# A change to a kernel

A Trainium2 kernel in raw Bass. Each change is traced through the code before it is run; then its result is given, and at the end why.

## The inputs

The reference program's inputs, by name, type and shape:

~~~text
L0_attn_x: float32 [2, 1024, 128]
L0_attn_wq: float32 [16, 64, 128]
L0_attn_wk: float32 [16, 64, 128]
L0_attn_wv: float32 [16, 64, 128]
L0_attn_wo: float32 [128, 1024]
L0_ffn_Wqkv: float32 [6, 128, 3072]
L0_ffn_q_scale: float32 [6, 64]
L0_ffn_k_scale: float32 [6, 64]
L0_ffn_Wo: float32 [6, 1024, 128]
L0_ffn_ln_g: float32 [6, 128]
L0_ffn_ln_b: float32 [6, 128]
L0_ffn_W1: float32 [6, 128, 682]
L0_ffn_b1: float32 [6, 682]
L0_ffn_W2: float32 [6, 341, 128]
L0_ffn_b2: float32 [6, 128]
L1_attn_norm_w: float32 [128]
L1_attn_Wq: float32 [128, 1024]
L1_attn_Wkv: float32 [128, 2048]
L1_attn_Wo: float32 [1024, 128]
L1_attn_q_gamma: float32 [16, 64]
L1_attn_k_gamma: float32 [16, 64]
L1_ffn_router_w: float32 [16, 128]
L1_ffn_bias: float32 [16]
L1_ffn_gate_w: float32 [16, 128, 128]
L1_ffn_up_w: float32 [16, 128, 128]
L1_ffn_down_w: float32 [16, 128, 128]
L1_ffn_sh_gate_w: float32 [128, 256]
L1_ffn_sh_up_w: float32 [128, 256]
L1_ffn_sh_down_w: float32 [256, 128]
~~~

## The kernel

This version passes the check below. Parts that the changes do not touch are left out, as marked.

~~~python
from contextlib import ExitStack
import numpy as np
import concourse.bass as bass
from concourse import mybir
from concourse.alu_op_type import AluOpType as ALU
F32 = mybir.dt.float32
F32R = mybir.dt.float32r
BF16 = mybir.dt.bfloat16
ACT = mybir.ActivationFunctionType
AX = mybir.AxisListType
P = 128
B, S, D = 2, 1024, 128
N = B * S
NT = N // P
H, DH = 16, 64
# ... lines 16 to 21 left out
CH = 512
# ... lines 23 to 32 left out
START = 4
def spread(ap, axis, n):
    a = ap.unsqueeze(axis)
    shape = list(a.shape)
    shape[axis] = n
    return a.broadcast_to(shape)
class Chain:
    def __init__(self, engine, sem, start=0):
        self.engine, self.sem, self.start, self.count = engine, sem, start, 0
    def link(self, instruction):
        instruction.then_inc(self.sem, 1)
        self.count += 1
        self.engine.wait_ge(self.sem, self.start + self.count)
# ... lines 46 to 54 left out
    def sb(name, shape, dt=F32):
        return ctx.enter_context(nc.sbuf_tensor(prefix + name, shape, dt))
# ... lines 57 to 68 left out
def load_and_norm(nc, m, d):
    with ExitStack() as ctx:
        sb, ps, sem = tensors(ctx, nc, "n0_")
# ... lines 72 to 84 left out
        def _(sp):
# ... lines 86 to 90 left out
            sp.dma_start(m.rot_base[:, :, :, :], d["rot_base"]).then_inc(const_in, 16)
# ... lines 92 to 95 left out
        def _(pool):
# ... lines 97 to 103 left out
            for b in range(B):
                nc.gpsimd.tensor_tensor(m.rot[:, b * 8:b * 8 + 8, :, :], m.rot_base[:, :, :, :],
                                        spread(m.rot_scale[:, :, :], 1, 8), ALU.mult).then_inc(zeros, 1)
# ... lines 107 to 110 left out
        def _(dve):
# ... lines 112 to 116 left out
            for t in range(NT):
                nc.vector.tensor_scalar(xn[:, t, :], m.x[:, t, :], mv[:, t, 0:1], rstd[:, t:t + 1],
                                        ALU.subtract, ALU.mult).then_inc(xn_ready, 1)
# ... lines 120 to 138 left out
def causal_attention(nc, m, d):
    TB = S // P
    STEPS = [(b, qi, e) for b in range(B) for qi in range(TB) for e in range(2)]
    NS = len(STEPS)
    PER_CHUNK = 8
# ... lines 144 to 149 left out
    with ExitStack() as ctx:
        sb, ps, sem = tensors(ctx, nc, "a0_")
# ... lines 152 to 166 left out
        names = ("w_in wo_in proj_ps q_ready k_ready v_ready s_ps max_done exp_done dchain norm_done t_ps "
                 "ev_act ev_dve pv_ps ot_ready wo_ps acc_done").split()
        (w_in, wo_in, proj_ps, q_ready, k_ready, v_ready, s_ps, max_done, exp_done, dchain, norm_done, t_ps,
# ... lines 170 to 175 left out
        def _(sp):
            with sp.Fori(0, PAIRS) as g:
                sp.wait_ge(proj_ps, START + g * 12)
                sp.dma_start(w[:, :, :], d["a_wqkv"][bass.ds(g, 1)].rearrange("g d x f -> (g d) x f")).then_inc(w_in, 16)
                sp.wait_ge(wo_ps, START + g * CHUNKS)
                sp.dma_start(wo[:, :], d["a_wo"][bass.ds(g, 1)].rearrange("g f d -> (g f) d")).then_inc(wo_in, 16)
        @block.tensor
        def _(pe):
# ... lines 184 to 207 left out
            def values(g, c):
                b, qc = c // 2, c % 2
                done = first_group[PER_CHUNK * (c + 1)]
                pe.wait_ge(ev_act, START + g * (NG // 2) + (done + 1) // 2)
                pe.wait_ge(ev_dve, START + g * (NG // 2) + done // 2)
# ... lines 213 to 220 left out
            def project(g, c):
                pe.wait_ge(ot_ready, START + g * CHUNKS + c + 1)
                pe.wait_ge(acc_done, START + g * CHUNKS + c)
                if c == 0:
                    pe.wait_ge(wo_in, START + (g + 1) * 16)
                nc.tensor.matmul(psW[:, :], wo[:, :], OT[:, :], start=True, stop=True).then_inc(wo_ps, 1)
            with pe.Fori(0, PAIRS) as g:
                pe.wait_ge(w_in, START + (g + 1) * 16)
                pe.wait_ge(exp_done, START + g * NS)
                for i in range(NCH):
                    for x in range(3):
# ... lines 232 to 243 left out
                        last.then_inc(proj_ps, 1)
# ... lines 245 to 259 left out
        def copy_out(engine, g, r, copy, done):
# ... lines 261 to 263 left out
            engine.wait_ge(t_ps, START + g * NG + r + 1)
            if c >= 2:
                engine.wait_ge(pv_ps, START + g * CHUNKS + c - 1)
            copy(probT[:, c % 2, e, k0:k0 + n, (qi % 4) * P:(qi % 4 + 1) * P],
                 psT[:, r % 2, 0:n * P].rearrange("p (k q) -> p k q", q=P)).then_inc(done, 1)
        @block.scalar
        def _(act):
            def copy(out, in_):
# ... lines 272 to 276 left out
            with act.Fori(0, PAIRS) as g:
                for i in range(NCH):
                    act.wait_ge(proj_ps, START + g * 12 + 3 * i + 1)
                    nc.scalar.activation(QT[:, i * CH:(i + 1) * CH], bank(3 * i), ACT.Copy, scale=DH ** -0.5)\
                        .then_inc(q_ready, 1)
                    act.wait_ge(proj_ps, START + g * 12 + 3 * i + 3)
                    nc.scalar.activation(V[:, 4 * i:4 * i + 4, :], bank(3 * i + 2).rearrange("p (t f) -> p t f", f=P),
                                         ACT.Copy).then_inc(v_ready, 1)
                for s in range(NS + 3):
                    if s % PER_CHUNK == 6 and s > PER_CHUNK:
                        heads_out(g, s // PER_CHUNK - 1)
                    if s >= 3:
                        for r in range(first_group[s - 3], first_group[s - 2]):
                            if r % 2 == 0:
                                copy_out(act, g, r, copy, ev_act)
# ... lines 292 to 300 left out
        def _(dve):
# ... lines 302 to 307 left out
            with dve.Fori(0, PAIRS) as g:
                for i in range(NCH):
                    dve.wait_ge(proj_ps, START + g * 12 + 3 * i + 2)
                    nc.vector.tensor_copy(KT[:, i * CH:(i + 1) * CH], bank(3 * i + 1)).then_inc(k_ready, 1)
                for s in range(NS + 3):
# ... lines 313 to 323 left out
                    if 1 <= s <= NS:
# ... lines 325 to 329 left out
                        nc.vector.tensor_scalar(prob[:, q, 0:keys], prob[:, q, 0:keys], rinv[:, q:q + 1], None,
                                                ALU.mult).then_inc(norm_done, 1)
                add_out(g, CHUNKS - 1)
def windowed_layers(nc, m, d):
    with ExitStack() as ctx:
        sb, ps, sem = tensors(ctx, nc, "b_")
        k = Memory()
        k.w_qkv = sb("w_qkv", [P, 3 * H * DH])
# ... lines 338 to 342 left out
        k.v = sb("v", [P, 2, 2, PAIRS * DH])
# ... lines 344 to 364 left out
class WindowAttention:
    NAMES = ("xs_ready v_ps k_ps q_ps sq_done rot_done ss_done khat_done v_ready win_even win_odd tr_ps tr_act s_ps "
# ... lines 367 to 369 left out
    def __init__(self, ctx, nc, k):
        sb, ps, sem = tensors(ctx, nc, "ba_")
        self.sems = [sem(name) for name in self.NAMES]
        (self.xs_ready, self.v_ps, self.k_ps, self.q_ps, self.sq_done, self.rot_done, self.ss_done, self.khat_done,
# ... lines 374 to 377 left out
    def emit(self, nc, m, d, k, layer):
        with ExitStack() as ctx:
            sb, ps, _ = tensors(ctx, nc, "bt_")
            W = H * DH
# ... lines 382 to 386 left out
            rn = sb("rn", [P, 2, H])
            hat = sb("hat", [P, 2, 2, W])
            QT = sb("QT", [P, PAIRS, P])
            win = sb("win", [P, 2, P // WIN, PAIRS * DH])
# ... lines 391 to 396 left out
            o = sb("o", [P, PAIRS, 2, DH])
# ... lines 398 to 415 left out
            def normed(engine, u, x):
                engine.tensor_tensor(hat[:, u, 1 - x, :].rearrange("p (hp e f) -> p e hp f", e=2, f=DH),
                                     t1[:, x, :].rearrange("p (e hp f) -> p e hp f", e=2, f=DH),
                                     spread(rn[:, x, :].rearrange("p (e hp) -> p e hp", e=2), 3, DH),
                                     ALU.mult).then_inc(s.khat_done, 1)
            block = ctx.enter_context(nc.Block())
            @block.sync
            def _(sp):
# ... lines 424 to 426 left out
                sp.dma_start(m.rot_scale[:, :, :], d["rot_scale"][bass.ds(layer + 1, 1)].rearrange("l a f -> (l a f)")
                             .partition_broadcast(P).rearrange("p (a f) -> p a f", f=DH)).then_inc(k.ffn_in, 16)
# ... lines 429 to 444 left out
            def _(pe):
                def project(n, u, what, first="v"):
                    ps_, third, done = {"v": (psA, 2, s.v_ps), "k": (psB, 1, s.k_ps), "q": (psA, 0, s.q_ps)}[what]
                    if what == first:
# ... lines 449 to 457 left out
                    last.then_inc(done, 1)
# ... lines 459 to 471 left out
                def hat_turn(dst, u, x, g):
                    transpose4(dst, lambda j: hat[:, u, x, (4 * g + j) * P:(4 * g + j + 1) * P])
                def scores(n, u):
                    pe.wait_ge(s.tr_act, START + layer * NACT + (4 if isinstance(n, int) and n == 0 else 2 + 8 * n))
# ... lines 476 to 490 left out
                def band_of(n):
                    b = m.band[:, bass.ds(n, 1), :] if not isinstance(n, int) else m.band[:, n:n + 1, :]
                    return b.broadcast_to([P, PAIRS, 2 * WIN])
                def values(n, u):
# ... lines 495 to 497 left out
                    for hp in range(PAIRS):
                        for e in range(2):
                            for w in range(P // WIN):
                                c = e * BANK + hp * DH
                                last = nc.tensor.matmul(
                                    psD[WIN * w:WIN * (w + 1), c:c + DH],
                                    probT[64 * e:64 * e + 64, hp, WIN * w:WIN * (w + 1)],
                                    win[64 * e:64 * e + 64, u, w, hp * DH:(hp + 1) * DH],
# ... lines 506 to 537 left out
                for n in range(2):
                    for what in "kvq":
                        project(n, n, what, first="k")
# ... lines 541 to 553 left out
            def _(act):
# ... lines 555 to 560 left out
                def square(n, what):
                    x = {"k": 0, "q": 1}[what]
                    act.wait_ge(s.k_ps if x == 0 else s.q_ps, START + base + n + 1)
                    if not isinstance(n, int):
                        act.wait_ge(s.ss_done, START + 2 * (base + n) + x - 1)
                    elif n == 1:
                        act.wait_ge(s.ss_done, START + 2 * base + x + 1)
# ... lines 568 to 615 left out
            def _(dve):
                def shift(n, u):
# ... lines 618 to 620 left out
                    nc.vector.tensor_scalar(xs[64:P, u, 0:1], m.xa[64:P, bass.ds(at, 1)],
                                            m.keep[64:P, bass.ds(n, 1)], None, ALU.mult).then_inc(s.xs_ready, 1)
                def rotate(n, u, what):
                    x = {"k": 0, "q": 1}[what]
                    src = (psB if x == 0 else psA)[:, :].rearrange("p (h c f) -> p h c f", c=2, f=DH // 2)
                    dve.wait_ge(s.sq_done, START + 2 * (base + n) + x + 1)
                    dve.wait_ge(s.khat_done, START + 2 * base + (2 * (n - 1) + x + 1 if not isinstance(n, int) or n >= 1
# ... lines 628 to 630 left out
                    cos = spread(table[:, a, :], 1, H)
                    sin = spread(table[:, a + 1, :].rearrange("p (c f) -> p c f", c=2), 1, H)
                    nc.vector.tensor_tensor(t1[:, x, :].rearrange("p (h f) -> p h f", f=DH),
                                            src.rearrange("p h c f -> p h (c f)"), cos, ALU.mult)
                    nc.vector.tensor_tensor(t2[:, x, :].rearrange("p (h c f) -> p h c f", c=2, f=DH // 2),
                                            src[:, :, ::-1, :], sin, ALU.mult).then_inc(s.rot_done, 1)
                def norms(n, what, link):
                    x = {"k": 0, "q": 1}[what]
                    link(n, nc.vector.tensor_reduce(ss[:, x, :], sq[:, x, :].rearrange("p (h f) -> p h f", f=DH), AX.X, ALU.add))
                    nc.vector.tensor_scalar(ss[:, x, :], ss[:, x, :], 1e-24, None, ALU.max).then_inc(s.ss_done, 1)
                def halo(n, u):
                    dve.wait_ge(s.tr_act, START + layer * NACT + 4 + 8 * n - 12)
                    dve.wait_ge(s.s_ps, START + base + n - 1)
                    nc.vector.tensor_scalar(k.KT[:, u, :, 0:WIN], k.KT[:, 1 - u, :, P:P + WIN],
                                            m.keep[:, bass.ds(n, 1)], None, ALU.mult).then_inc(s.halo_done, 1)
                def subtract_maximum(n, link):
# ... lines 647 to 650 left out
                    nc.vector.tensor_tensor(sc[:, :].rearrange("p (h j) -> p h j", j=2 * WIN), scores,
                                            spread(mx[:, :], 2, 2 * WIN), ALU.subtract).then_inc(s.sub_done, 1)
                def iteration(n, u, projecting, last):
# ... lines 654 to 669 left out
                    nc.vector.tensor_tensor(o[:, :, :, :].rearrange("p h e f -> p e h f"),
                                            psD[:, :].rearrange("p (e h f) -> p e h f", e=2, f=DH),
                                            spread(rr[:, :].rearrange("p (e h) -> p e h", e=2), 3, DH),
                                            ALU.mult).then_inc(s.norm_done, 1)
# ... lines 674 to 684 left out
                done = [0]
                def link0(n, ins):
                    ins.then_inc(s.dchain, 1)
                    done[0] += 1
                    dve.wait_ge(s.dchain, START + layer * (CPT * NT + 2) + done[0])
# ... lines 690 to 695 left out
                for x in range(2):
                    dve.wait_ge(s.pchain, START + 2 * (2 * base + x) + 2)
                    normed(nc.vector, 0, x)
# ... lines 699 to 703 left out
                nc.vector.tensor_scalar(k.KT[:, 1, :, 0:WIN], k.KT[:, 0, :, P:P + WIN], m.keep[:, 1:2], None,
                                        ALU.mult).then_inc(s.halo_done, 1)
# ... lines 706 to 712 left out
            def _(pool):
                def finish(n, u, what):
                    x = {"k": 0, "q": 1}[what]
                    count = 2 * (base + n) + x
                    pool.wait_ge(s.ss_done, START + count + 1)
                    nc.gpsimd.tensor_tensor(rn[:, x, :], ss[:, x, :], m.minus_half[:, 0:H], ALU.pow).then_inc(s.pchain, 1)
# ... lines 719 to 721 left out
                    if not isinstance(n, int):
                        pool.wait_ge(s.tr_ps, START + layer * NTURN + 4 + 9 * (n - 2))
                    normed(nc.gpsimd, u, x)
                for x in range(2):
                    pool.wait_ge(s.ss_done, START + 2 * base + x + 1)
                    nc.gpsimd.tensor_tensor(rn[:, x, :], ss[:, x, :], m.minus_half[:, 0:H], ALU.pow)\
# ... lines 728 to 734 left out
class GatedFfn:
    NAMES = "xs_ready f_ps stat_done rstd_done xn_ready b_ps xnT_ready ga_ps gelu_done h_done y_ps y_done rot_done dchain".split()
    def __init__(self, ctx, nc, k):
        sb, ps, sem = tensors(ctx, nc, "bf_")
# ... lines 739 to 741 left out
    def emit(self, nc, m, d, k, layer):
        with ExitStack() as ctx:
# ... lines 744 to 836 left out
            def _(dve):
                def shift(c):
                    first = c * CH + 1
# ... lines 840 to 842 left out
                    nc.vector.tensor_copy(xs[64:P, c % 2, skip:CH], m.xb[64:P, first - 1 + skip:first + CH - 1])
                    nc.vector.tensor_copy(xs[0:64, c % 2, :], m.xb[0:64, first:first + CH]).then_inc(s.xs_ready, 1)
# ... lines 845 to 856 left out
                def normalise(c):
# ... lines 858 to 860 left out
                    for t in range(T):
                        last = nc.vector.tensor_scalar(xn[:, t, :], psF[:, t * P:(t + 1) * P], mv[:, t, 0:1],
                                                       rstd[:, t:t + 1], ALU.subtract, ALU.mult)
                    last.then_inc(s.xn_ready, 1)
                def gated(c, i):
# ... lines 866 to 870 left out
                    nc.vector.scalar_tensor_tensor(out=h[0:width, c % 2, i, :], in0=psG[0:width, n % 2, 0, :],
                                                   scalar=k.cols[0:width, 3 + i:4 + i], in1=gel[0:width, n % 2, :],
                                                   op0=ALU.add, op1=ALU.mult).then_inc(s.h_done, 1)
# ... lines 874 to 900 left out
            def _(pool):
# ... lines 902 to 906 left out
                for b in range(B):
                    nc.gpsimd.tensor_tensor(m.rot[:, b * 8:b * 8 + 8, :, :], m.rot_base[:, :, :, :],
                                            spread(m.rot_scale[:, :, :], 1, 8), ALU.mult).then_inc(s.rot_done, 1)
def second_norm(nc, m, d):
    with ExitStack() as ctx:
        sb, ps, sem = tensors(ctx, nc, "n1_")
# ... lines 913 to 986 left out
        @block.gpsimd
        def _(pool):
            for i, out in enumerate((rstd, rrms)):
                pool.wait_ge(stat_done, i + 1)
                nc.gpsimd.tensor_tensor(out[:, :], eps_sum[:, :], m.minus_half[:, 0:NT], ALU.pow).then_inc(pow_done, 1)
        @block.vector
        def _(dve):
            chain = Chain(dve, dchain)
            v = nc.vector
            chain.link(v.tensor_tensor(m.branchT[:, :], m.branchT[:, :], m.xa[:, 1:1 + N], ALU.add))
            for c in range(NCH):
                dve.wait_ge(x_ps, T4 * (c + 1))
                tiles = slice(T4 * c, T4 * (c + 1))
                last = v.tensor_tensor(m.x[:, tiles, :], m.x[:, tiles, :],
                                       psX[:, c, :].rearrange("p (t f) -> p t f", f=D), ALU.add)
            chain.link(last)
            norm_statistics(nc, dve, chain.link, m.x, stats, mv, NT)
            v.tensor_scalar(eps_sum[:, :], mv[:, :, 1], LN_EPS, None, ALU.add).then_inc(stat_done, 1)
            dve.wait_ge(pow_done, 1)
            for t in range(NT):
                last = v.tensor_scalar(xn[:, t, :], m.x[:, t, :], mv[:, t, 0:1], rstd[:, t:t + 1],
                                       ALU.subtract, ALU.mult)
            last.then_inc(xn_ready, 1)
            dve.wait_ge(xn_ready, 1)
            chain.link(v.tensor_tensor(xr[:, :, :], xn[:, :, :], xn[:, :, :], ALU.mult))
            chain.link(v.tensor_reduce(ms[:, :], xr[:, :, :], AX.X, ALU.add))
            v.tensor_scalar(eps_sum[:, :], ms[:, :], 1.0 / D, RMS_EPS, ALU.mult, ALU.add).then_inc(stat_done, 1)
            dve.wait_ge(pow_done, 2)
            v.tensor_tensor(xr[:, :, :], xn[:, :, :], spread(rrms[:, :], 2, D), ALU.mult).then_inc(xn_ready, 1)
            def ranks(x, n):
                big = [P, NT, n, n]
                a = above[:, 0:NT * n * n].rearrange("p (t i j) -> p t i j", i=n, j=n)
                q = equal[:, 0:NT * n * n].rearrange("p (t i j) -> p t i j", i=n, j=n)
                mine, other = spread(x, 3, n), spread(x, 2, n)
                v.tensor_tensor(a, other, mine, ALU.is_gt)
                chain.link(v.tensor_tensor(q, other, mine, ALU.is_equal))
                chain.link(v.tensor_tensor(q, q, spread(lower[:, 0:n, 0:n], 1, NT), ALU.mult))
                chain.link(v.tensor_tensor(a, a, q, ALU.add))
                chain.link(v.tensor_reduce(rank[:, 0:NT * n].rearrange("p (t i) -> p t i", i=n), a, AX.X, ALU.add))
            dve.wait_ge(in_, 64)
            dve.wait_ge(score_done, 1)
            chain.link(v.tensor_tensor(s[:, :, :], score[:, :, :], spread(bias[:, :], 1, NT), ALU.add))
            by_pair = s[:, :, :].rearrange("p t (g c a) -> p (t g) c a", g=GROUPS, a=2)
            v.tensor_tensor(pair_max[:, :, :], by_pair[:, :, :, 0], by_pair[:, :, :, 1], ALU.max)
            chain.link(v.tensor_tensor(pair_min[:, :, :], by_pair[:, :, :, 0], by_pair[:, :, :, 1], ALU.min))
            v.tensor_tensor(top[:, :], pair_max[:, :, 0], pair_max[:, :, 1], ALU.max)
            v.tensor_tensor(second[:, :], pair_max[:, :, 0], pair_max[:, :, 1], ALU.min)
            chain.link(v.tensor_tensor(pair_min[:, :, 0], pair_min[:, :, 0], pair_min[:, :, 1], ALU.max))
            chain.link(v.tensor_tensor(second[:, :], second[:, :], pair_min[:, :, 0], ALU.max))
            chain.link(v.tensor_tensor(gscore[:, :, :].rearrange("p t g -> p (t g)"), top[:, :], second[:, :], ALU.add))
            ranks(gscore[:, :, :], GROUPS)
            rank_g = rank[:, 0:NT * GROUPS].rearrange("p (t i) -> p t i", i=GROUPS)
            chain.link(v.tensor_scalar(gsel[:, :, :], rank_g, float(TOP_GROUPS), None, ALU.is_lt))
            chain.link(v.tensor_scalar(gout[:, :, :], gsel[:, :, :], -1.0, None, ALU.add))
            by_group = masked[:, :, :].rearrange("p t (g c) -> p (t g) c", g=GROUPS)
            flat = gsel[:, :, :].rearrange("p t g -> p (t g)"), gout[:, :, :].rearrange("p t g -> p (t g)")
            chain.link(v.tensor_tensor(by_group, s[:, :, :].rearrange("p t (g c) -> p (t g) c", g=GROUPS),
                                       spread(flat[0], 2, E // GROUPS), ALU.mult))
            chain.link(v.tensor_tensor(by_group, by_group, spread(flat[1], 2, E // GROUPS), ALU.add))
            ranks(masked[:, :, :], E)
            chain.link(v.tensor_scalar(masked[:, :, :], rank[:, :].rearrange("p (t i) -> p t i", i=E), float(TOP_K),
                                       None, ALU.is_lt))
            chain.link(v.tensor_tensor(masked[:, :, :], masked[:, :, :], score[:, :, :], ALU.mult))
            chain.link(v.tensor_reduce(wsum[:, :], masked[:, :, :], AX.X, ALU.add))
            chain.link(v.tensor_scalar(wsum[:, :], wsum[:, :], 1e-20, None, ALU.add))
            chain.link(v.reciprocal(wsum[:, :], wsum[:, :]))
            chain.link(v.tensor_scalar(wsum[:, :], wsum[:, :], ROUTE_SCALE, None, ALU.mult))
            v.tensor_tensor(m.combine[:, 0:E, :].rearrange("p e t -> p t e"), masked[:, :, :],
                            spread(wsum[:, :], 2, E), ALU.mult)
            v.memset(m.combine[:, E:NE, :], 1.0)
def capped_attention(nc, m, d):
    TB = S // P
    NS = B * TB * 2
    NJ = NS // 2
    with ExitStack() as ctx:
        sb, ps, sem = tensors(ctx, nc, "c_")
        gamma = sb("gamma", [P, PAIRS + 1, 4])
        factor = sb("factor", [P, PAIRS + 1, 4])
        fac = sb("fac", [P, 4])
        w = sb("w", [P, 3 * P])
# ... lines 1067 to 1073 stand in the diff
        K_hi = sb("K_hi", [P, 2, N], F32R)
        K_lo = sb("K_lo", [P, 2, N], F32R)
        th = sb("th", [P, 4, S])
# ... lines 1077 to 1082 stand in the diff
        psO = ps("psO", [P, S])
        psL = ps("psL", [P, BANK])
        psW = ps("psW", [P, BANK])
        names = ("g_in w_in wo_in proj_ps raw_ready ss_done rn_done hat_done h_ps hi_done lo_done st_ps tanh_done "
                 "exp_done acc_done pv_ps sum_ps rec_done ot_ready wo_ps add_done dchain factor_done").split()
        (g_in, w_in, wo_in, proj_ps, raw_ready, ss_done, rn_done, hat_done, h_ps, hi_done, lo_done, st_ps, tanh_done,
         exp_done, acc_done, pv_ps, sum_ps, rec_done, ot_ready, wo_ps, add_done, dchain, factor_done) = sems = \
            [sem(name) for name in names]
        start_semaphores(nc, m, sems)
        block = ctx.enter_context(nc.Block())
        def prepared(g, b):
            return 2 * g + 1 + b, (1 - b) * TB
        EARLY = {2: [0, 1], 3: [4, 5]}
        LATE = {2: [2, 3], 3: [6, 7]}
        TURNS = [(0, 0), (0, 1), (1, 0), (1, 1)]
        SHIFT = 2
        @block.sync
        def _(sp):
            sp.dma_start(gamma[:, :, :], d["c_gamma"].rearrange("a p x -> p a x")).then_inc(g_in, 16)
            sp.dma_start(w[:, :], d["c_wqkv"][0].rearrange("d x f -> d (x f)")).then_inc(w_in, 16)
            with sp.Fori(0, PAIRS) as g:
                sp.wait_ge(wo_ps, START + g * 2 * B)
                sp.dma_start(wo[:, :], d["c_wo"][bass.ds(g, 1)].rearrange("g f d -> (g f) d")).then_inc(wo_in, 16)
                sp.wait_ge(proj_ps, START + (g + 1) * NT)
                sp.dma_start(w[:, :], d["c_wqkv"][bass.ds(g + 1, 1)].rearrange("g d x f -> (g d) (x f)"))\
                    .then_inc(w_in, 16)
            sp.wait_ge(g_in, START + 16)
            sp.wait_ge(w_in, START + (PAIRS + 1) * 16)
            sp.wait_ge(wo_in, START + PAIRS * 16)
        @block.tensor
        def _(pe):
            def scores(g, s):
                b, kt, e = s % NS // (2 * TB), s // 2 % TB, s % 2
                if s % (2 * TB) == 0:
                    half = 2 * g + s // (2 * TB)
                    pe.wait_ge(lo_done, START + 8 * half + 6)
                pe.wait_ge(tanh_done, START + g * NS + s - 1)
                keys = slice(b * S + kt * P, b * S + (kt + 1) * P)
                for K in (K_hi, K_lo):
                    for c in range(2):
                        last = nc.tensor.matmul(psS[:, e, c * BANK:(c + 1) * BANK], K[:, e, keys],
                                                Q[:, e, b * S + c * BANK:b * S + (c + 1) * BANK],
                                                start=K is K_hi, stop=K is K_lo)
                last.then_inc(st_ps, 1)
            def values(g, j):
                b, kt = j // TB % B, j % TB
                pe.wait_ge(exp_done, START + g * NS + 2 * j + 2)
                if kt == 0:
                    pe.wait_ge(ot_ready, START + g * 2 * B + 2 * (j // TB))
                for c in range(2):
                    for e in range(2):
                        last = nc.tensor.matmul(psO[64 * e:64 * e + 64, c * BANK:(c + 1) * BANK],
                                                raw[:, b * TB + kt, 2 * P + 64 * e:2 * P + 64 * e + 64],
                                                prob[:, (2 * j + e) % 4, c * BANK:(c + 1) * BANK],
                                                start=kt == 0, stop=kt == TB - 1)
                last.then_inc(pv_ps, 1)
            def sums(g, b):
                half, _ = prepared(g, b)
                pe.wait_ge(lo_done, START + 8 * half + 8)
                pe.wait_ge(acc_done, START + g * NS + (b + 1) * 2 * TB)
                for c, out in enumerate((psL, psW)):
                    for e in range(2):
                        last = nc.tensor.matmul(out[64 * e:64 * e + 64, :], m.ones[:, 0:64],
                                                acc[b][:, e, c * BANK:(c + 1) * BANK], start=True, stop=True)
                    last.then_inc(sum_ps, 1)
            def project_out(g, b):
                if b == 0:
                    pe.wait_ge(wo_in, START + (g + 1) * 16)
                for c, out in enumerate((psL, psW)):
                    pe.wait_ge(ot_ready, START + g * 2 * B + 2 * b + c + 1)
                    for t in range(4):
                        last = nc.tensor.matmul(out[:, t * P:(t + 1) * P], OT[:, (4 * c + t) * P:(4 * c + t + 1) * P],
                                                wo[:, :], start=True, stop=True)
                    last.then_inc(wo_ps, 1)
            def project_in(g, b, t):
                half, first = prepared(g, b)
                if t == 0:
                    pe.wait_ge(lo_done, START + 8 * half)
                    pe.wait_ge(add_done, START + 2 * (half - 1))
                    if b == 1:
                        pe.wait_ge(w_in, START + (g + 2) * 16)
                if t >= 2:
                    pe.wait_ge(raw_ready, START + TB * half + t - 1)
                nc.tensor.matmul((psW, psL)[t % 2][:, 0:3 * P], m.xrT[:, (first + t) * P:(first + t + 1) * P], w[:, :],
                                 start=True, stop=True).then_inc(proj_ps, 1)
            def transposes(g, b, n):
                half, first = prepared(g, b)
                i, x = TURNS[n]
                pe.wait_ge(hat_done, START + 4 * half + 2 * i + 2)
                if n == 0:
                    pe.wait_ge(raw_ready, START + TB * (half + 1))
                for e, out in enumerate((psW, psL)):
# ... lines 1175 to 1181 stand in the diff
                project_in(-1, 1, t)
            for n in range(4):
                transposes(-1, 1, n)
            scores(0, 0)
            scores(0, 1)
            def key_tile(g, j, start):
                b, kt = j // TB, j % TB
                scores(g, 2 * j + 2)
                for t in EARLY.get(kt, []):
                    project_in(g, b, t)
                if kt in (5, 6):
                    transposes(g, b, 2 * kt - 10)
                if kt != 1 and j > 0:
                    values(g, j - 1)
                scores(g, 2 * j + 3)
                if kt == 0 and j > 0:
                    sums(g, b - 1)
                if kt == 1:
                    values(g, j - 1)
                    if not start:
                        project_out(g, b - 1)
                for t in LATE.get(kt, []):
                    project_in(g, b, t)
                if kt in (5, 6):
                    transposes(g, b, 2 * kt - 9)
            for j in range(SHIFT):
                key_tile(0, j, True)
            with pe.Fori(0, PAIRS) as g:
                for j in range(SHIFT, NJ + SHIFT):
                    key_tile(g, j, False)
            for c in range(2):
                for e in range(2):
                    nc.tensor.matmul(psO[64 * e:64 * e + 64, c * BANK:(c + 1) * BANK], m.identb[:, 0:64],
                                     m.band[:, 0:BANK // (2 * WIN), :], start=False, stop=True)
        @block.scalar
        def _(act):
            def tanh(g, s):
                act.wait_ge(st_ps, START + g * NS + s + 1)
                act.wait_ge(exp_done, START + g * NS + s - 3)
                nc.scalar.activation(th[:, s % 4, :], psS[:, s % 2, :], ACT.Tanh, scale=1.0 / SOFTCLAMP)\
                    .then_inc(tanh_done, 1)
            def exponential(g, s):
                act.wait_ge(tanh_done, START + g * NS + s + 1)
                act.wait_ge(pv_ps, START + g * NJ + (s - 4) // 2 + 1)
                act.wait_ge(acc_done, START + g * NS + s - 3)
                nc.scalar.activation(prob[:, s % 4, :], th[:, s % 4, :], ACT.Exp,
                                     scale=SOFTCLAMP * DH ** -0.5).then_inc(exp_done, 1)
            def raw_out(g, b, t):
                half, first = prepared(g, b)
                act.wait_ge(proj_ps, START + TB * half + t + 1)
                nc.scalar.activation(raw[:, first + t, :], (psW, psL)[t % 2][:, 0:3 * P], ACT.Copy)\
                    .then_inc(raw_ready, 1)
            def split_hi(g, b, n):
                half, first = prepared(g, b)
                i, x = TURNS[n]
                if n == 0 and b == 1:
                    act.wait_ge(factor_done, START + g + 3)
                tokens = slice((first + 4 * i) * P, (first + 4 * i + 4) * P)
                for e in range(2):
                    act.wait_ge(h_ps, START + 8 * half + 2 * n + e + 1)
                    nc.scalar.activation((Q, K_hi)[x][:, e, tokens], (psW, psL)[e][:, :], ACT.Copy,
                                         scale=fac[:, 2 * x + e:2 * x + e + 1]).then_inc(hi_done, 1)
            for t in range(TB):
                raw_out(-1, 1, t)
            for n in range(4):
                split_hi(-1, 1, n)
            tanh(0, 0)
            tanh(0, 1)
            exponential(0, 0)
            def key_tile(g, j):
                b, kt = j // TB, j % TB
                if kt in (6, 7):
                    split_hi(g, b, 2 * kt - 11)
                tanh(g, 2 * j + 2)
                exponential(g, 2 * j + 1)
                for t in EARLY.get(kt, []):
                    raw_out(g, b, t)
                if kt in (5, 6):
                    split_hi(g, b, 2 * kt - 10)
                tanh(g, 2 * j + 3)
                exponential(g, 2 * j + 2)
                for t in LATE.get(kt, []):
                    raw_out(g, b, t)
            for j in range(SHIFT):
                key_tile(0, j)
            with act.Fori(0, PAIRS) as g:
                for j in range(SHIFT, NJ + SHIFT):
# ... lines 1269 to 1275 stand in the diff
        def _(pool):
            def norms(g, b, i):
                half, first = prepared(g, b)
                pool.wait_ge(ss_done, START + 2 * half + i + 1)
                tiles = slice(first + 4 * i, first + 4 * i + 4)
                nc.gpsimd.tensor_tensor(rn[:, tiles, :], ss[:, tiles, :],
# ... lines 1282 to 1288 stand in the diff
            with pool.Fori(0, PAIRS) as g:
                for b in range(B):
                    for i in range(2):
                        norms(g, b, i)
        @block.vector
        def _(dve):
            v = nc.vector
            def squares(g, b, i):
                half, first = prepared(g, b)
                chain = Chain(dve, dchain, START + 4 * half + 2 * i)
                tiles = slice(first + 4 * i, first + 4 * i + 4)
                dve.wait_ge(raw_ready, START + TB * half + 4 * i + 4)
                qk = raw[:, tiles, 0:2 * P]
                chain.link(v.tensor_tensor(sq[:, :, :], qk, qk, ALU.mult))
                chain.link(v.tensor_reduce(ss[:, tiles, :], sq[:, :, :].rearrange("p t (h f) -> p t h f", f=DH),
                                           AX.X, ALU.add))
                v.tensor_scalar(ss[:, tiles, :], ss[:, tiles, :], 1e-24, None, ALU.max).then_inc(ss_done, 1)
# ... lines 1306 to 1312 stand in the diff
                v.tensor_copy(fac[:, :], factor[:, bass.ds(g + 1, 1), :].rearrange("p g x -> p (g x)"))\
                    .then_inc(factor_done, 1)
            def split_lo(g, b, n):
                half, first = prepared(g, b)
                i, x = TURNS[n]
                tokens = slice((first + 4 * i) * P, (first + 4 * i + 4) * P)
                for e in range(2):
                    rows = slice(64 if x == 0 else 0, P)
                    dve.wait_ge(hi_done, START + 8 * half + 2 * n + e + 1)
                    v.scalar_tensor_tensor(out=(Q, K_lo)[x][rows, e, tokens], in0=(psW, psL)[e][rows, :],
                                           scalar=fac[rows, 2 * x + e:2 * x + e + 1],
                                           in1=(Q, K_hi)[x][rows, e, tokens], op0=ALU.mult, op1=ALU.subtract)\
                        .then_inc(lo_done, 1)
            def accumulate(g, s):
                kt, e = s // 2 % TB, s % 2
                dve.wait_ge(exp_done, START + g * NS + s + 1)
                a = acc[s // (2 * TB) % B]
                if kt == 0:
                    dve.wait_ge(sum_ps, START + g * 2 * B + s // (2 * TB) * 2 - 2)
                    v.tensor_copy(a[:, e, :], prob[:, s % 4, :]).then_inc(acc_done, 1)
                else:
                    dve.wait_ge(acc_done, START + g * NS + s - 1)
                    v.tensor_tensor(a[:, e, :], a[:, e, :], prob[:, s % 4, :], ALU.add).then_inc(acc_done, 1)
            def reciprocals(g, b):
                for c, sums in enumerate((psL, psW)):
                    dve.wait_ge(sum_ps, START + g * 2 * B + 2 * b + c + 1)
                    v.reciprocal(rec[:, c, :], sums[:, :]).then_inc(rec_done, 1)
            def divide(g, b):
                first = START + g * 2 * B + 2 * b
                dve.wait_ge(wo_ps, first)
                dve.wait_ge(pv_ps, START + g * NJ + (b + 1) * TB)
                for c in range(2):
                    dve.wait_ge(rec_done, first + c + 1)
                    v.tensor_tensor(OT[:, c * BANK:(c + 1) * BANK], psO[:, c * BANK:(c + 1) * BANK],
                                    rec[:, c, :], ALU.mult).then_inc(ot_ready, 1)
            def add_out(g, b):
                for c, out in enumerate((psL, psW)):
                    dve.wait_ge(wo_ps, START + g * 2 * B + 2 * b + c + 1)
                    tiles = slice(b * TB + 4 * c, b * TB + 4 * c + 4)
                    v.tensor_tensor(m.x[:, tiles, :], m.x[:, tiles, :],
                                    out[:, :].rearrange("p (t f) -> p t f", f=D), ALU.add).then_inc(add_done, 1)
            dve.wait_ge(g_in, START + 16)
            v.tensor_scalar(factor[:, :, :], gamma[:, :, :], 1.0, DH ** 0.5, ALU.add, ALU.mult).then_inc(factor_done, 1)
            dve.wait_ge(factor_done, START + 1)
            v.tensor_copy(fac[:, :], factor[:, 0, :]).then_inc(factor_done, 1)
            for i in range(2):
                squares(-1, 1, i)
            for n in range(4):
                if n % 2 == 0:
                    second_copy(-1, 1, n // 2)
                split_lo(-1, 1, n)
            accumulate(0, 0)
            def key_tile(g, j, start):
                b, kt = j // TB, j % TB
                if kt == 3:
                    squares(g, b, 0)
                if kt == 4:
                    squares(g, b, 1)
                    second_copy(g, b, 0)
                if kt in (6, 7):
                    split_lo(g, b, 2 * kt - 11)
                if kt == 0 and j > 0:
                    reciprocals(g, b - 1)
                if kt == 5:
                    accumulate(g, 2 * j + 1)
                    split_lo(g, b, 0)
                elif kt == 6:
                    second_copy(g, b, 1)
                    accumulate(g, 2 * j + 1)
                    split_lo(g, b, 2)
                else:
                    accumulate(g, 2 * j + 1)
                if kt == 0 and j > 0:
                    divide(g, b - 1)
                accumulate(g, 2 * j + 2)
                if kt == 1 and not start:
                    add_out(g, b - 1)
                if j == TB:
                    factors(g)
            for j in range(SHIFT):
                key_tile(0, j, True)
# ... lines 1394 to 1396 left out
def experts(nc, m, d, out):
    with ExitStack() as ctx:
        sb, ps, sem = tensors(ctx, nc, "e_")
# ... lines 1400 to 1410 left out
        w_in = (w_in_even, w_in_odd)
# ... lines 1412 to 1414 left out
        def _(sp):
            def load(i, u):
                e = 2 * i + u
                sp.dma_start(w_gu[:, u, :, :], d["e_gate_up"][bass.ds(e, 1)].rearrange("e d x f -> (e d) x f"))\
                    .then_inc(w_in[u], 16)
                sp.dma_start(w_down[:, u, :], d["e_down"][bass.ds(e, 1)].rearrange("e f d -> (e f) d"))\
                    .then_inc(w_in[u], 16)
# ... lines 1422 to 1433 left out
        def _(pe):
            def gate_up(i, c):
                u = c // NCH
                if c % NCH == 0:
                    pe.wait_ge(w_in[u], START + (i + 1) * 32)
# ... lines 1439 to 1464 left out
        def _(dve):
            v = nc.vector
            def add(i, c):
                dve.wait_ge(y_ps, START + PER * i + c + 1)
                for t in range(4):
                    tile = (c % NCH) * 4 + t
                    last = v.scalar_tensor_tensor(out=m.x[:, tile, :], in0=psY[:, c % 2, t * P:(t + 1) * P],
                                                  scalar=weight[:, c // NCH, tile:tile + 1], in1=m.x[:, tile, :],
                                                  op0=ALU.mult, op1=ALU.add)
                last.then_inc(y_done, 1)
            with dve.Fori(0, NE // 2) as i:
# ... lines 1476 to 1480 left out
                for c in range(PER):
# ... lines 1482 to 1484 left out
                    v.tensor_tensor(hT[:, c % 2, :], psU[:, c % 2, :], sg[:, c % 2, :], ALU.mult).then_inc(h_done, 1)
# ... lines 1486 to 1488 left out
def persistent(ctx, nc):
    sb, _, _ = tensors(ctx, nc, "")
# ... lines 1491 to 1503 left out
    m.rot_base = sb("rot_base", [P, S // P, 4, DH])
    m.rot_scale = sb("rot_scale", [P, 4, DH])
    m.rot = sb("rot", [P, NT, 4, DH])
# ... lines 1507 to 1510 left out
def shape_constants():
# ... lines 1512 to 1523 left out
    half = np.arange(0, DH, 2, dtype=np.float32)
    inv_freq = (1.0 / np.float32(10000.0) ** (half / np.float32(DH))).astype(np.float32)
    t = np.arange(S, dtype=np.float32)
    freqs = (t[:, None] * inv_freq[None, :]).astype(np.float32).astype(np.float64)
    base = ((half + np.float32(0.4 * DH)) / np.float32(1.4 * DH)).astype(np.float32)
# ... lines 1529 to 1535 left out
    tabs = np.stack([a.reshape(S, DH) for a in tabs], axis=1).astype(np.float32)
    c["rot_base"] = np.ascontiguousarray(tabs.reshape(S // P, P, 4, DH).transpose(1, 0, 2, 3))
    c["lower"] = (np.arange(E)[None, :] < np.arange(E)[:, None]).astype(np.float32)
    return c
def laid_out(i):
# ... lines 1541 to 1549 left out
    def swapped(s):
        return np.concatenate([s[:, DH // 2:], s[:, :DH // 2]], axis=1)
    qs, ks = f["L0_ffn_q_scale"], f["L0_ffn_k_scale"]
    a["rot_scale"] = again(np.stack([qs, swapped(qs), ks, swapped(ks)], axis=1))
    w = f["L0_ffn_Wqkv"].reshape(LAYERS, D, 3, PAIRS, 2, DH).transpose(0, 1, 2, 4, 3, 5)
    a["b_wqkv"] = again(w.reshape(LAYERS, D, 3 * H * DH))
# ... lines 1556 to 1566 left out
    gamma = np.stack([f["L1_attn_q_gamma"].reshape(PAIRS, 2, DH), f["L1_attn_k_gamma"].reshape(PAIRS, 2, DH)], axis=1)
    a["c_gamma"] = again(np.tile(gamma.reshape(PAIRS, 4, DH).transpose(0, 2, 1), (1, 2, 1)))
# ... lines 1569 to 1597 left out
~~~

## The check

Each version is built for the chip and then run in the instruction-level simulator with its race detector on. The run must end, and the outputs must be finite and agree with the reference within bounds. A version can fail by a data race, a semaphore race, a deadlock, NaN or inf, wrong values, a read of memory that it has not written, or a refusal by the build. The simulator fills memory that was never written with NaN and refuses most reads of bytes that still belong to an earlier tile.

## Change 1, to the kernel above

~~~diff
--- before.py
+++ after.py
@@ -1067,7 +1067,6 @@
         wo = sb("wo", [P, D])
         raw = sb("raw", [P, NT, 3 * P])
         sq = sb("sq", [P, 4, 2 * P])
-        hat = sb("hat", [P, 4, 4, 2, DH])
         ss = sb("ss", [P, NT, 4])
         rn = sb("rn", [P, NT, 4])
         Q = sb("Q", [P, 2, N], F32R)
@@ -1077,6 +1076,7 @@
         prob = sb("prob", [P, 4, S])
         tables = m.rot[:, :, :, :].rearrange("p n a f -> p (n a f)")
         acc = [a.rearrange("p (e q) -> p e q", e=2) for a in (tables[:, 0:2 * S], m.branchT[:, :])]
+        hat = [sb("hat", [P, 4, 4, 2, DH]), m.rot_base[:, :, :, :].rearrange("p a b f -> p (a b f)").rearrange("p (t h c f) -> p t h c f", h=4, c=2, f=DH)]
         rec = tables[:, 2 * S:3 * S].rearrange("p (c q) -> p c q", c=2)
         OT = tables[:, 3 * S:4 * S]
         psS = ps("psS", [P, 2, S])
@@ -1175,7 +1175,7 @@
                     if n >= 1:
                         pe.wait_ge(lo_done, START + 8 * half + 2 * n - 1 + e)
                     for t in range(4):
-                        head = hat[:, t, 2 * x + e, :, :].rearrange("p c f -> p (c f)")
+                        head = hat[i][:, t, 2 * x + e, :, :].rearrange("p c f -> p (c f)")
                         last = nc.tensor.transpose(out[:, t * P:(t + 1) * P], head, m.ident[:, :])
                     last.then_inc(h_ps, 1)
             for t in range(TB):
@@ -1269,7 +1269,7 @@
                     key_tile(g, j)
         def normed(engine, first, i):
             tiles = slice(first + 4 * i, first + 4 * i + 4)
-            engine.tensor_tensor(hat[:, :, :, 0 if engine is nc.gpsimd else 1, :],
+            engine.tensor_tensor(hat[i][:, :, :, 0 if engine is nc.gpsimd else 1, :],
                                  raw[:, tiles, 0:2 * P].rearrange("p t (h f) -> p t h f", f=DH),
                                  spread(rn[:, tiles, :], 3, DH), ALU.mult).then_inc(hat_done, 1)
         @block.gpsimd
@@ -1282,7 +1282,8 @@
                                         m.minus_half[:, 0:16].rearrange("p (t h) -> p t h", h=4), ALU.pow)\
                     .then_inc(rn_done, 1)
                 pool.wait_ge(rn_done, START + 2 * half + i + 1)
-                pool.wait_ge(h_ps, START + 8 * half + 4 * i)
+                if not isinstance(g, int):
+                    pool.wait_ge(h_ps, START + 8 * (half - 1) + 4 * i + 4)
                 normed(nc.gpsimd, first, i)
             for i in range(2):
                 norms(-1, 1, i)
@@ -1306,7 +1307,8 @@
             def second_copy(g, b, i):
                 half, first = prepared(g, b)
                 dve.wait_ge(rn_done, START + 2 * half + i + 1)
-                dve.wait_ge(h_ps, START + 8 * half + 4 * i)
+                if not isinstance(g, int):
+                    dve.wait_ge(h_ps, START + 8 * (half - 1) + 4 * i + 4)
                 normed(v, first, i)
             def factors(g):
                 dve.wait_ge(hi_done, START + 16 * (g + 1))
~~~

### Trace

1. Hunks in order.
- The single `hat` allocation `[P, 4, 4, 2, DH]` goes.
- `hat` becomes a list: slot 0 is a fresh SBUF tensor of the old shape, slot 1 a view of `m.rot_base`.
- `transposes` reads `hat[i]`.
- `normed` writes `hat[i]`.
- In Pool's `norms`, the wait `h_ps >= START + 8 * half + 4 * i` becomes `START + 8 * (half - 1) + 4 * i + 4`, and only for a non-int `g`.
- `second_copy` on DVE gets the same new wait.

2. Shape and space. `rot_base` is `[P, S // P, 4, DH]` = 8*4*64 = 2048 fp32 per partition. The view `(t h c f)` with h=4, c=2, f=64 gives t=4, so 4*4*2*64 = 2048, an exact fit. One allocation of that size goes and one comes, so SBUF does not grow. Both slots are fp32 SBUF, legal for Pool, DVE and the PE transpose.

3. Is `rot_base` still needed? Printed readers are the `m.rot` products in `load_and_norm` and in `GatedFfn`. `capped_attention` already overwrites `m.rot` through `tables` as `acc`, `rec` and `OT`. No printed line in it or in `experts` reads `rot_base`. The call sequence is left out; the printed lines show no later reader.

4. Are the slots reused safely? Each half adds 8 to `h_ps`: n=0,1 (i=0) take it to 8*half+4, n=2,3 (i=1) to 8*half+8. The last reader of `hat[i]` before half `half` is that turn of half-1, ending at 8*(half-1)+4*i+4. For half=1: i=0 waits for START+4, i=1 for START+8. In a middle half 8: START+60 and START+64. In the last half, 16: START+124 and START+128. All equal the count after the needed reads. The int case is only g=-1, half=0, with no earlier reader; `key_tile(0, j)` with j=0,1 reaches no `second_copy`. The overwrite hazard is closed by the new wait.

5. The removed wait also held i=1 back until the i=0 transposes were complete. Who depended on that? The reader waits `pe.wait_ge(hat_done, START + 4 * half + 2 * i + 2)`, and `hat_done` has two incrementing engines: `normed` on Pool (c=0) and on DVE (c=1). Each half makes four increments: Pool i=0, DVE i=0, Pool i=1, DVE i=1. For i=0 the wait means "two of them", intended as Pool i=0 and DVE i=0.

6. Before the change Pool i=1 needed `h_ps >= START + 8*half + 4`, which needs the i=0 transposes, which need both i=0 copies. So START+4*half+2 could be made up only by the right pair. After it, with half=0: Pool runs `norms(-1, 1, 0)` and then `norms(-1, 1, 1)` with no `h_ps` wait at all.

7. Does something else order Pool i=1 after DVE i=0? Pool i=1 waits `ss_done >= START + 2`, then its own `rn_done >= START + 2`. In the prologue DVE runs `squares` for i=0 and i=1 first, and only then `second_copy(-1, 1, 0)`. So `ss_done` can reach START+2 before the DVE copy of i=0 is issued. After that increment the Pool power and multiply, and DVE's `normed(v, first, 0)`, run free of each other. Nothing on Pool waits for DVE's `hat_done`.

8. A middle trip agrees. At kt=4 DVE issues `squares(g, b, 1)` and then `second_copy(g, b, 0)`. Pool i=1 waits for that `squares`, and for `h_ps >= START + 8*half`, whose transposes belong to the previous half. Both can be met while DVE's i=0 copy is outstanding. Then `hat_done` at START+4*half+2 can be Pool i=0 plus Pool i=1.

9. What follows: PE may pass its wait at n=0 and transpose `hat[0][:, t, 2*x + e, :, :]`, whose c=1 half DVE may still be writing. Timing usually favours DVE, since Pool must do the power first and the Trainium skill's GPSIMD page puts a two-input Pool elementwise op about twice as slow as DVE. That is likelihood, not ordering. Could PE's other waits close it? The n=0 wait is on `raw_ready`, an ACT semaphore earlier than the copy; at n=0 no `lo_done` wait applies. It stays open.

10. The i=1 wait, START+4*half+4, needs all four increments. Can the next half's Pool i=0 supply one? That write needs `ss_done` of the next half, issued by DVE after `split_lo` of n=3, which follows from PE reading the full i=1 data. That count holds.

11. Weighing: aliasing, sizes and reuse counts hold. The surviving fault is the shared counter `hat_done`, whose i=0 threshold can now be met by different increments. It is present from the prologue on. The unordered read of `hat[0]` is its consequence, so the forecast is that the detector names the ambiguous wait first, with a data race as the second choice.

Verdict before the run: it fails with a semaphore race (chance of passing: 6 in 100).

### Result

The version failed with a semaphore race.

~~~text
SemaphoreRace: Pool (I-5784) increments semaphore 185:c_hat_done from 6 to 7 and is not ordered after PE (I-4608)'s wait for it >= 6, which can be met by DVE (I-5861) (incremented it to 5) and also by this update: on hardware the wait may pass after either.
~~~

## Trying a fix

Steps 6 and 7 found this. PE I-4608's 6 is START + 2 at half 0; DVE I-5861 reached 5, and Pool I-5784, going from 6 to 7, is `normed` for i=1. Pool must wait for both earlier copies; DVE's i=1 copy already follows `split_lo`.

~~~diff
--- before.py
+++ after.py
@@ -1278,4 +1278,5 @@
                 half, first = prepared(g, b)
                 pool.wait_ge(ss_done, START + 2 * half + i + 1)
+                pool.wait_ge(hat_done, START + 4 * half + 2 * i)
                 tiles = slice(first + 4 * i, first + 4 * i + 4)
                 nc.gpsimd.tensor_tensor(rn[:, tiles, :], ss[:, tiles, :],
~~~

Pool's i=1 increment now follows both increments that PE's i=0 wait counts, so it cannot stand in for either. DVE's i=0 copy needs only Pool's i=0 power and older transposes, so no cycle arises. At i=0 the count covers completed halves, and at half 0 it is START. Both `hat` slots remain. The remaining risk is a hidden fault, such as a left-out use of `m.rot_base`. Chance of passing: 88 in 100.

The patched version passed the check.

The run confirms that the added wait closes the race, and the check reports no second fault; the patched version was not run on a chip. It cures the fault and keeps both `hat` slots. It gives up overlap: Pool's i=1 power and multiply now follow DVE's i=0 copy. The forecast's "needs only" is false: that copy also follows both `squares` calls on DVE. The power need not wait for that copy, because only the multiply increments `hat_done`; a version with the wait just before `normed(nc.gpsimd, first, i)` was not run.

## Why change 1 failed

For a wait for at least a count, an increment that the wait did not count, and that could stand in for one that it counted, must be ordered after the wait, or after the increments that it counted. That is the checker's rule. Before the change, Pool's `h_ps` wait gave the first kind of order.

A chip could be harmed: the architecture page of the Trainium skill says engines synchronise only through semaphores, so PE could transpose `hat[0]` before DVE's part is written.

The trace in hindsight. The forecast was right. Steps 5 to 7 decided it, and they hold. Step 3 rests on the call sequence, and step 4 on DVE's loop, both left out; the patched version keeps the two-slot `hat` and the new thresholds and passes, which settles both doubts for the simulator. Step 8's middle-trip case was not run as a failure. The data race named second has the same cause, and the patched version does not have it.

To carry over. When double-buffering loosens a reuse wait, check every counter that two engines increment: the removed wait may have been all that kept one engine's second increment from standing in for the other's first.
